# Row-max step of the attention pipeline divided into a VectorE negation step and a TensorE/ScalarE/DMA transpose step, with the schedule rearranged around them

A Trainium2 kernel in raw Bass, reviewed for correctness before it was run.

## The reference

~~~python
import numpy as np
import jax
import jax.numpy as jnp
def _softmax(x, axis=-1):
    return jax.nn.softmax(x, axis=axis)
def _gelu(x):
    return jax.nn.gelu(x, approximate=True)
def _silu(x):
    return jax.nn.silu(x)
def _sigmoid(x):
    return jax.nn.sigmoid(x)
def _layernorm(x, axis=-1, eps=1e-05):
    m = jnp.mean(x, axis=axis, keepdims=True)
    v = jnp.var(x, axis=axis, keepdims=True)
    return (x - m) / jnp.sqrt(v + eps)
def _scatter_add(tgt, idx, src, axis=0):
    return tgt.at[idx].add(src)
def _segment_sum(src, seg, n):
    return jax.ops.segment_sum(src, seg, n)
kernel_name = 'mk_xattn_seq_d2_seqx_r4_98caf2'
def setup_inputs(seed: int=0):
    np.random.seed(seed)
    _w = jnp.asarray
    def _rec_inputs():
        import jax
        import jax.numpy as jnp
        _rk = jax.random.key(seed)
        x = 0.0003765 + 1 * jax.random.normal(jax.random.fold_in(_rk, 1), (16, 256, 256), jnp.float32)
        _lenS = 256 - jax.random.randint(jax.random.fold_in(_rk, 7), (16,), 0, max(1, 256 // 4) + 1, jnp.int32)
        _lenS2 = 256 - jax.random.randint(jax.random.fold_in(_rk, 8), (16,), 0, max(1, 256 // 4) + 1, jnp.int32)
        _ctx_1024P = jax.random.normal(jax.random.fold_in(_rk, 11), (16, 16, 256), jnp.float32)
        _ctx_1024c = jax.random.dirichlet(jax.random.fold_in(_rk, 511), 0.3 * jnp.ones((16,), jnp.float32), (16, 256))
        _ctx_1024t = jnp.einsum('bsk,bkd->bsd', _ctx_1024c, _ctx_1024P)
        _ctx_1024t = _ctx_1024t * jax.lax.rsqrt(jnp.mean(jnp.square(_ctx_1024t)) + 1e-12) * 0.953939
        ctx_1024 = -0.000292821 + 1.00034 * (_ctx_1024t + 0.3 * jax.random.normal(jax.random.fold_in(_rk, 611), (16, 256, 256), jnp.float32))
        _validS = jnp.arange(256)[None, :] < _lenS[:, None]
        _validS2 = jnp.arange(256)[None, :] < _lenS2[:, None]
        _causal = jnp.tril(jnp.ones((256, 256), dtype=bool))
        mask_Bx1x1xS2_if1 = jnp.where(jnp.ones((16, 1, 1, 256), dtype=bool), 1, 0).astype(jnp.int32)
        mask_1x1xSxS_bk0 = jnp.logical_not(jnp.broadcast_to(_validS[0:1, None, None, :], (1, 1, 256, 256)))
        return (x, ctx_1024, mask_Bx1x1xS2_if1, mask_1x1xSxS_bk0)
    x, ctx_1024, mask_Bx1x1xS2_if1, mask_1x1xSxS_bk0 = _rec_inputs()
    def _L0_xattn_setup():
        import jax, jax.numpy as jnp
        import numpy as np
        EMBED = 256
        HEADS = 16
        HEAD_DIM = EMBED // HEADS
        FF = 4 * EMBED
        EPS = 1e-05
        def layernorm(x, g, b):
            mu = jnp.mean(x, axis=-1, keepdims=True)
            var = jnp.mean((x - mu) ** 2, axis=-1, keepdims=True)
            return (x - mu) * jax.lax.rsqrt(var + EPS) * g + b
        key = jax.random.key(seed)
        ks = jax.random.split(key, 16)
        B, S = (2, 512)
        f32 = jnp.float32
        inp = {'value': jax.random.normal(ks[0], (B, S, EMBED), f32), 'key': jax.random.normal(ks[1], (B, S, EMBED), f32), 'query': jax.random.normal(ks[2], (B, S, EMBED), f32), 'mask': jnp.ones((B, 1, 1, S), jnp.int32), 'wv': jax.random.normal(ks[3], (HEAD_DIM, HEAD_DIM), f32) * 0.02, 'wk': jax.random.normal(ks[4], (HEAD_DIM, HEAD_DIM), f32) * 0.02, 'wq': jax.random.normal(ks[5], (HEAD_DIM, HEAD_DIM), f32) * 0.02, 'w_out': jax.random.normal(ks[6], (EMBED, EMBED), f32) * 0.02, 'b_out': jnp.zeros((EMBED,), f32), 'g1': jnp.ones((EMBED,), f32), 'beta1': jnp.zeros((EMBED,), f32), 'w_ff1': jax.random.normal(ks[7], (EMBED, FF), f32) * 0.02, 'b_ff1': jnp.zeros((FF,), f32), 'w_ff2': jax.random.normal(ks[8], (FF, EMBED), f32) * 0.02, 'b_ff2': jnp.zeros((EMBED,), f32), 'g2': jnp.ones((EMBED,), f32), 'beta2': jnp.zeros((EMBED,), f32)}
        return inp
    _L0_xattn_all = _L0_xattn_setup()
    _L0_xattn_in = {k: v for k, v in _L0_xattn_all.items() if k in ('wv', 'wk', 'wq', 'w_out', 'b_out', 'g1', 'beta1', 'w_ff1', 'b_ff1', 'w_ff2', 'b_ff2', 'g2', 'beta2')}
    del _L0_xattn_all
    def _L1_xattn_setup():
        import jax, jax.numpy as jnp
        import numpy as np
        EMBED_DIM = 256
        NUM_HEADS = 16
        HEAD_DIM = EMBED_DIM // NUM_HEADS
        FF_DIM = 1024
        B, T, S = (2, 512, 512)
        LN_EPS = 1e-05
        def _layernorm(x, g, b):
            mu = jnp.mean(x, -1, keepdims=True)
            var = jnp.mean(jnp.square(x - mu), -1, keepdims=True)
            return (x - mu) * jax.lax.rsqrt(var + LN_EPS) * g + b
        def _mha(q_in, k_in, v_in, wq, bq, wk, bk, wv, bv, wo, bo, mask=None):
            Bq, Tq, C = q_in.shape
            Tk = k_in.shape[1]
            Q = (q_in @ wq + bq).reshape(Bq, Tq, NUM_HEADS, HEAD_DIM)
            K = (k_in @ wk + bk).reshape(Bq, Tk, NUM_HEADS, HEAD_DIM)
            V = (v_in @ wv + bv).reshape(Bq, Tk, NUM_HEADS, HEAD_DIM)
            scores = jnp.einsum('bqhd,bkhd->bhqk', Q, K) / np.sqrt(HEAD_DIM)
            if mask is not None:
                scores = jnp.where(mask, scores, -jnp.inf)
            attn = jax.nn.softmax(scores, axis=-1)
            out = jnp.einsum('bhqk,bkhd->bqhd', attn, V).reshape(Bq, Tq, C)
            return out @ wo + bo
        key = jax.random.key(seed)
        ks = jax.random.split(key, 20)
        sd = 1.0 / np.sqrt(EMBED_DIM)
        d = {'x': jax.random.normal(ks[0], (B, T, EMBED_DIM), jnp.float32), 'encoder_outputs': jax.random.normal(ks[1], (B, S, EMBED_DIM), jnp.float32), 'tgt_mask': jnp.tril(jnp.ones((T, T), bool))[None, None]}
        names = ['sa_wq', 'sa_wk', 'sa_wv', 'sa_wo', 'ca_wq', 'ca_wk', 'ca_wv', 'ca_wo']
        for i, n in enumerate(names):
            d[n] = jax.random.normal(ks[2 + i], (EMBED_DIM, EMBED_DIM), jnp.float32) * sd
            d[n.replace('w', 'b')] = jnp.zeros((EMBED_DIM,), jnp.float32)
        d['ff_w1'] = jax.random.normal(ks[10], (EMBED_DIM, FF_DIM), jnp.float32) * sd
        d['ff_b1'] = jnp.zeros((FF_DIM,), jnp.float32)
        d['ff_w2'] = jax.random.normal(ks[11], (FF_DIM, EMBED_DIM), jnp.float32) * (1.0 / np.sqrt(FF_DIM))
        d['ff_b2'] = jnp.zeros((EMBED_DIM,), jnp.float32)
        for i in (1, 2, 3):
            d[f'ln{i}_g'] = jnp.ones((EMBED_DIM,), jnp.float32)
            d[f'ln{i}_b'] = jnp.zeros((EMBED_DIM,), jnp.float32)
        return d
    _L1_xattn_all = _L1_xattn_setup()
    _L1_xattn_in = {k: v for k, v in _L1_xattn_all.items() if k in ('sa_wq', 'sa_bq', 'sa_wk', 'sa_bk', 'sa_wv', 'sa_bv', 'sa_wo', 'sa_bo', 'ca_wq', 'ca_bq', 'ca_wk', 'ca_bk', 'ca_wv', 'ca_bv', 'ca_wo', 'ca_bo', 'ff_w1', 'ff_b1', 'ff_w2', 'ff_b2', 'ln1_g', 'ln1_b', 'ln2_g', 'ln2_b', 'ln3_g', 'ln3_b')}
    del _L1_xattn_all
    return {'x': x, 'ctx_1024': ctx_1024, 'mask_Bx1x1xS2_if1': mask_Bx1x1xS2_if1, 'mask_1x1xSxS_bk0': mask_1x1xSxS_bk0, 'L0_xattn_wv': _L0_xattn_in['wv'], 'L0_xattn_wk': _L0_xattn_in['wk'], 'L0_xattn_wq': _L0_xattn_in['wq'], 'L0_xattn_w_out': _L0_xattn_in['w_out'], 'L0_xattn_b_out': _L0_xattn_in['b_out'], 'L0_xattn_g1': _L0_xattn_in['g1'], 'L0_xattn_beta1': _L0_xattn_in['beta1'], 'L0_xattn_w_ff1': _L0_xattn_in['w_ff1'], 'L0_xattn_b_ff1': _L0_xattn_in['b_ff1'], 'L0_xattn_w_ff2': _L0_xattn_in['w_ff2'], 'L0_xattn_b_ff2': _L0_xattn_in['b_ff2'], 'L0_xattn_g2': _L0_xattn_in['g2'], 'L0_xattn_beta2': _L0_xattn_in['beta2'], 'L1_xattn_sa_wq': _L1_xattn_in['sa_wq'], 'L1_xattn_sa_bq': _L1_xattn_in['sa_bq'], 'L1_xattn_sa_wk': _L1_xattn_in['sa_wk'], 'L1_xattn_sa_bk': _L1_xattn_in['sa_bk'], 'L1_xattn_sa_wv': _L1_xattn_in['sa_wv'], 'L1_xattn_sa_bv': _L1_xattn_in['sa_bv'], 'L1_xattn_sa_wo': _L1_xattn_in['sa_wo'], 'L1_xattn_sa_bo': _L1_xattn_in['sa_bo'], 'L1_xattn_ca_wq': _L1_xattn_in['ca_wq'], 'L1_xattn_ca_bq': _L1_xattn_in['ca_bq'], 'L1_xattn_ca_wk': _L1_xattn_in['ca_wk'], 'L1_xattn_ca_bk': _L1_xattn_in['ca_bk'], 'L1_xattn_ca_wv': _L1_xattn_in['ca_wv'], 'L1_xattn_ca_bv': _L1_xattn_in['ca_bv'], 'L1_xattn_ca_wo': _L1_xattn_in['ca_wo'], 'L1_xattn_ca_bo': _L1_xattn_in['ca_bo'], 'L1_xattn_ff_w1': _L1_xattn_in['ff_w1'], 'L1_xattn_ff_b1': _L1_xattn_in['ff_b1'], 'L1_xattn_ff_w2': _L1_xattn_in['ff_w2'], 'L1_xattn_ff_b2': _L1_xattn_in['ff_b2'], 'L1_xattn_ln1_g': _L1_xattn_in['ln1_g'], 'L1_xattn_ln1_b': _L1_xattn_in['ln1_b'], 'L1_xattn_ln2_g': _L1_xattn_in['ln2_g'], 'L1_xattn_ln2_b': _L1_xattn_in['ln2_b'], 'L1_xattn_ln3_g': _L1_xattn_in['ln3_g'], 'L1_xattn_ln3_b': _L1_xattn_in['ln3_b']}
def reference(x, ctx_1024, mask_Bx1x1xS2_if1, mask_1x1xSxS_bk0, L0_xattn_wv, L0_xattn_wk, L0_xattn_wq, L0_xattn_w_out, L0_xattn_b_out, L0_xattn_g1, L0_xattn_beta1, L0_xattn_w_ff1, L0_xattn_b_ff1, L0_xattn_w_ff2, L0_xattn_b_ff2, L0_xattn_g2, L0_xattn_beta2, L1_xattn_sa_wq, L1_xattn_sa_bq, L1_xattn_sa_wk, L1_xattn_sa_bk, L1_xattn_sa_wv, L1_xattn_sa_bv, L1_xattn_sa_wo, L1_xattn_sa_bo, L1_xattn_ca_wq, L1_xattn_ca_bq, L1_xattn_ca_wk, L1_xattn_ca_bk, L1_xattn_ca_wv, L1_xattn_ca_bv, L1_xattn_ca_wo, L1_xattn_ca_bo, L1_xattn_ff_w1, L1_xattn_ff_b1, L1_xattn_ff_w2, L1_xattn_ff_b2, L1_xattn_ln1_g, L1_xattn_ln1_b, L1_xattn_ln2_g, L1_xattn_ln2_b, L1_xattn_ln3_g, L1_xattn_ln3_b):
    import jax
    import jax.numpy as jnp
    def _L0_xattn_ref(value, key, query, mask, wv, wk, wq, w_out, b_out, g1, beta1, w_ff1, b_ff1, w_ff2, b_ff2, g2, beta2):
        import jax, jax.numpy as jnp
        import numpy as np
        EMBED = 256
        HEADS = 16
        HEAD_DIM = EMBED // HEADS
        FF = 4 * EMBED
        EPS = 1e-05
        def layernorm(x, g, b):
            mu = jnp.mean(x, axis=-1, keepdims=True)
            var = jnp.mean((x - mu) ** 2, axis=-1, keepdims=True)
            return (x - mu) * jax.lax.rsqrt(var + EPS) * g + b
        B, S, E = query.shape
        v = value.reshape(B, -1, HEADS, HEAD_DIM) @ wv
        k = key.reshape(B, -1, HEADS, HEAD_DIM) @ wk
        q = query.reshape(B, -1, HEADS, HEAD_DIM) @ wq
        scores = jnp.einsum('bqhd,bkhd->bhqk', q, k)
        scores = jnp.where(mask == 0, jnp.float32(-1e+20), scores)
        attn = jax.nn.softmax(scores / jnp.sqrt(jnp.float32(EMBED)), axis=-1)
        out = jnp.einsum('bhqk,bkhd->bqhd', attn, v).reshape(B, S, E)
        attention = out @ w_out + b_out
        x = layernorm(attention + query, g1, beta1)
        ff = jax.nn.relu(x @ w_ff1 + b_ff1) @ w_ff2 + b_ff2
        return layernorm(ff + x, g2, beta2)
    def _L1_xattn_ref(x, encoder_outputs, tgt_mask, sa_wq, sa_bq, sa_wk, sa_bk, sa_wv, sa_bv, sa_wo, sa_bo, ca_wq, ca_bq, ca_wk, ca_bk, ca_wv, ca_bv, ca_wo, ca_bo, ff_w1, ff_b1, ff_w2, ff_b2, ln1_g, ln1_b, ln2_g, ln2_b, ln3_g, ln3_b):
        import jax, jax.numpy as jnp
        import numpy as np
        EMBED_DIM = 256
        NUM_HEADS = 16
        HEAD_DIM = EMBED_DIM // NUM_HEADS
        FF_DIM = 1024
        B, T, S = (2, 512, 512)
        LN_EPS = 1e-05
        def _layernorm(x, g, b):
            mu = jnp.mean(x, -1, keepdims=True)
            var = jnp.mean(jnp.square(x - mu), -1, keepdims=True)
            return (x - mu) * jax.lax.rsqrt(var + LN_EPS) * g + b
        def _mha(q_in, k_in, v_in, wq, bq, wk, bk, wv, bv, wo, bo, mask=None):
            Bq, Tq, C = q_in.shape
            Tk = k_in.shape[1]
            Q = (q_in @ wq + bq).reshape(Bq, Tq, NUM_HEADS, HEAD_DIM)
            K = (k_in @ wk + bk).reshape(Bq, Tk, NUM_HEADS, HEAD_DIM)
            V = (v_in @ wv + bv).reshape(Bq, Tk, NUM_HEADS, HEAD_DIM)
            scores = jnp.einsum('bqhd,bkhd->bhqk', Q, K) / np.sqrt(HEAD_DIM)
            if mask is not None:
                scores = jnp.where(mask, scores, -jnp.inf)
            attn = jax.nn.softmax(scores, axis=-1)
            out = jnp.einsum('bhqk,bkhd->bqhd', attn, V).reshape(Bq, Tq, C)
            return out @ wo + bo
        h = _layernorm(x, ln1_g, ln1_b)
        x = x + _mha(h, h, h, sa_wq, sa_bq, sa_wk, sa_bk, sa_wv, sa_bv, sa_wo, sa_bo, tgt_mask)
        h = _layernorm(x, ln2_g, ln2_b)
        x = x + _mha(h, encoder_outputs, encoder_outputs, ca_wq, ca_bq, ca_wk, ca_bk, ca_wv, ca_bv, ca_wo, ca_bo, None)
        h = _layernorm(x, ln3_g, ln3_b)
        ff = jax.nn.relu(h @ ff_w1 + ff_b1) @ ff_w2 + ff_b2
        return x + ff
    x = _L0_xattn_ref(ctx_1024, ctx_1024, x, mask_Bx1x1xS2_if1, L0_xattn_wv, L0_xattn_wk, L0_xattn_wq, L0_xattn_w_out, L0_xattn_b_out, L0_xattn_g1, L0_xattn_beta1, L0_xattn_w_ff1, L0_xattn_b_ff1, L0_xattn_w_ff2, L0_xattn_b_ff2, L0_xattn_g2, L0_xattn_beta2)
    x = _L1_xattn_ref(x, ctx_1024, mask_1x1xSxS_bk0, L1_xattn_sa_wq, L1_xattn_sa_bq, L1_xattn_sa_wk, L1_xattn_sa_bk, L1_xattn_sa_wv, L1_xattn_sa_bv, L1_xattn_sa_wo, L1_xattn_sa_bo, L1_xattn_ca_wq, L1_xattn_ca_bq, L1_xattn_ca_wk, L1_xattn_ca_bk, L1_xattn_ca_wv, L1_xattn_ca_bv, L1_xattn_ca_wo, L1_xattn_ca_bo, L1_xattn_ff_w1, L1_xattn_ff_b1, L1_xattn_ff_w2, L1_xattn_ff_b2, L1_xattn_ln1_g, L1_xattn_ln1_b, L1_xattn_ln2_g, L1_xattn_ln2_b, L1_xattn_ln3_g, L1_xattn_ln3_b)
    return x
_drawn_inputs = setup_inputs
def setup_inputs(seed=0):
    import zlib
    import numpy as np
    out = dict(_drawn_inputs(seed))
    spreads = {'L0_xattn_b_out': (0.0, 0.1),
     'L0_xattn_g1': (1.0, 0.2),
     'L0_xattn_beta1': (0.0, 0.1),
     'L0_xattn_b_ff1': (0.0, 0.1),
     'L0_xattn_b_ff2': (0.0, 0.1),
     'L0_xattn_g2': (1.0, 0.2),
     'L0_xattn_beta2': (0.0, 0.1),
     'L1_xattn_sa_bq': (0.0, 0.345),
     'L1_xattn_sa_bk': (0.0, 2.0),
     'L1_xattn_sa_bv': (0.0, 0.1),
     'L1_xattn_sa_bo': (0.0, 0.1),
     'L1_xattn_ca_bq': (0.0, 0.435),
     'L1_xattn_ca_bk': (0.0, 2.0),
     'L1_xattn_ca_bv': (0.0, 0.1),
     'L1_xattn_ca_bo': (0.0, 0.1),
     'L1_xattn_ff_b1': (0.0, 0.1),
     'L1_xattn_ff_b2': (0.0, 0.1),
     'L1_xattn_ln1_g': (1.0, 0.2),
     'L1_xattn_ln1_b': (0.0, 0.1),
     'L1_xattn_ln2_g': (1.0, 0.2),
     'L1_xattn_ln2_b': (0.0, 0.447),
     'L1_xattn_ln3_g': (1.0, 0.2),
     'L1_xattn_ln3_b': (0.0, 0.1)}
    factors = {'L0_xattn_wv': 3.928,
     'L0_xattn_wk': 48.818,
     'L0_xattn_wq': 50.355,
     'L0_xattn_w_out': 4.007}
    for name, (base, spread) in spreads.items():
        noise = np.random.default_rng([zlib.crc32(name.encode()), seed]).standard_normal(out[name].shape)
        drawn = base * np.exp(spread * noise) if base else spread * noise
        out[name] = jnp.asarray(drawn.astype(out[name].dtype))
    for name, factor in factors.items():
        out[name] = (out[name] * factor).astype(out[name].dtype)
    return out
~~~

## The kernel before

This version passed the check below.

Parts that the change does not touch are left out, as marked.

~~~python
from contextlib import ExitStack
import concourse.bass as bass
from concourse import mybir
ALU = mybir.AluOpType
ACT = mybir.ActivationFunctionType
AX = mybir.AxisListType
F32 = mybir.dt.float32
F32R = mybir.dt.float32r
BF16 = mybir.dt.bfloat16
I32 = mybir.dt.int32
U8 = mybir.dt.uint8
P = 128
B, S, E = 16, 256, 256
H, HD = 16, 16
FF = 1024
LANES = 2
NI = B // LANES
FT = E // P
TT = S // P
NF = FF // P
HALVES, SLOTS = 2, 8
GROUPS = 4
HROWS = 64
R_MASK, R_A, R_B, R_C, R_MAX = 0, 1, 17, 33, 49
K_MAXPASS, K_EXPPASS = 49, 51
EPS = 1e-5
L0_MASKED = -1e20 / 16.0
L1_MASKED = -1e30
ROWS = ["g0", "be0", "g1", "be1", "g2", "be2", "g3", "be3", "g4", "be4",
        "b_res0", "b_ff0", "b_o1", "b_o2", "b_ff1", "bv1", "bv2"]
RI = {n: i for i, n in enumerate(ROWS)}
C_Q, C_K, C_F = 0, 4, 8
NCOLS = 8 + 2 * NF
COSTS = {
    "load": [("sync", 0.9), ("wire", 3.5)], "r0": [("sync", 1.3), ("wire", 2.0)],
    "stq": [("sync", 3.8), ("wire", 2.0)], "stk": [("sync", 3.8), ("wire", 2.0)],
    "tc": [("tensor", 0.6), ("scalar", 0.6), ("vector", 0.7)], "tx": [("tensor", 0.6), ("scalar", 0.6)],
    "th": [("tensor", 0.6), ("scalar", 0.6), ("vector", 0.7)],
    "q": [("tensor", 2.0), ("scalar", 0.9), ("vector", 0.9)], "k": [("tensor", 2.0), ("scalar", 0.9), ("vector", 0.9)],
    "v": [("tensor", 2.0), ("vector", 0.8)], "v0": [("gpsimd", 2.3)], "rx": [("gpsimd", 1.5)],
    "max": [("tensor", 0.4), ("vector", 0.65)],
    "nm": [("vector", 0.6), ("tensor", 0.2), ("scalar", 0.4), ("sync", 1.3), ("wire", 2.0)],
    "exp": [("tensor", 0.4), ("scalar", 0.55)], "pv": [("tensor", 1.6), ("vector", 1.2)],
    "oc": [("vector", 0.7), ("sync", 2.5), ("wire", 2.0)], "o": [("tensor", 2.2), ("vector", 0.7)],
    "ls": [("vector", 1.1), ("gpsimd", 1.0)], "ln": [("vector", 1.8)], "rs": [("gpsimd", 1.5)],
    "ff1": [("tensor", 1.8), ("scalar", 0.9)], "ff2": [("tensor", 8.0), ("vector", 0.7)],
    "store": [("sync", 0.5), ("wire", 3.0)]}
HELD = [(("max0",), ("nm0",), 1), (("max1",), ("nm1",), 1), (("exp",), ("oc",), 1), (("tx", "ff1"), ("q", "ff2"), 1), (("q",), ("stq",), 1), (("k",), ("stk",), 1),
        (("load",), ("rx",), 2)]
ATTENTION_AFTER = {}
LAG = 2
SETUP_LOADS, SETUP_DMAS = 15, 25
SETUP_ACT = 2
SETUP_DVE_CHAIN = 17
SETUP_DVE = SETUP_DVE_CHAIN + 1
def needed(x):
    kind, l, s = x[:3]
    if kind in ("tc", "tx", "v0"):
        return [("load", 0, s)]
    if kind == "rx":
        return [("v0", 0, s)]
    if kind == "th":
        return [("ln", (0, 2, 3, 4)[l], s)]
    if kind == "q":
        return [("th", l, s) if l else ("tx", 0, s)]
    if kind in ("k", "v"):
        return [("th", 1, s)] if l == 1 else [("tc", 0, s)]
    if kind == "stq":
        return [("q", l, s)]
    if kind == "stk":
        return [("k", l, s) if l else ("tc", 0, s)]
    if kind == "max":
        return [("stq", l, s), ("stk", l, s)] + ([("r0", l, s)] if l < 2 else [])
    if kind == "nm":
        return [("max", l, s, x[3], TT - 1, 1, HALVES - 1)]
    if kind == "exp":
        return [("nm", l, s, x[3] // 2)]
    if kind == "pv":
        return [("exp", l, s, x[3], TT - 1, HALVES - 1), ("v", l, s) if l else ("v0", 0, s)]
    if kind == "oc":
        return [("pv", l, s, GROUPS - 1)]
    if kind == "o":
        return [("oc", l, s), [("rx", 0, s), ("rs", 1, s), ("rs", 3, s)][l]]
    if kind == "ls":
        return [(("o", 0, s), ("ff2", 0, s), ("ln", 1, s), ("o", 1, s), ("o", 2, s))[l]]
    if kind == "ln":
        return [("ls", l, s)]
    if kind == "rs":
        return [(("ln", 0, s), ("ln", 1, s), None, ("o", 1, s), ("o", 2, s))[l]]
    if kind == "ff1":
        return [("th", 3 * l, s)]
    if kind == "ff2":
        return [("ff1", l, s, NF // 2 - 1)]
    return [("ff2", 1, s)] if kind == "store" else []
def is_dense(x):
    return x[0] in ("tx", "tc", "q", "k", "v", "nm", "o", "th", "ff1", "ff2")
def name(x):
    return f"{x[0]}{x[3]}" if x[0] in ("max", "nm") else x[0]
def merge(streams):
    clock, done, ring, owner, out = {}, {}, {}, {}, []
# ... lines 101 to 105 left out
    def start(x, m, who):
        needs = [(y, m) for y in needed(x)]
        if x[0] == "max" and x[:3] in ATTENTION_AFTER:
            y, turn = ATTENTION_AFTER[x[:3]]
            needs.append((y, m + turn))
        if any(y in pending for y in needs):
            return None
        if any(name(x) in first and owner.get(n, who // by) != who // by for n, (first, last, by) in enumerate(HELD)):
            return None
        waits = [done.get(y, 0.0) for y in needs] + [clock.get(COSTS[x[0]][0][0], 0.0)]
        return max(waits + [ring.get(ring_of(x), (0.0, 0.0))[0]])
    while pending:
        heads = [(start(*steps[0], who), -left[who], who) for who, steps in enumerate(streams)
                 if steps and start(*steps[0], who) is not None]
        now, _, who = min(heads)
        x, m = streams[who].pop(0)
        for n, (first, last, by) in enumerate(HELD):
            if name(x) in first:
                owner[n] = who // by
            if name(x) in last and owner.get(n) == who // by:
                del owner[n]
        for engine, us in COSTS[x[0]]:
            now = max(now + 0.1, clock.get(engine, 0.0) if engine != "wire" else 0.0) + us
            clock[engine] = now
            left[who] -= us
        done[x, m] = now
        if ring_of(x) in ("dense", "max", "exp", "pv"):
            ring[ring_of(x)] = (ring.get(ring_of(x), (0.0, 0.0))[1], now)
        pending.discard((x, m))
        out.append((x, m))
    return out
def attend(l, s):
    def maxes(hs):
        return [("max", l, s, hs, t, sp, h) for t in range(TT) for sp in range(2) for h in range(HALVES)]
    exps = [("exp", l, s, g, kt, h) for g in range(GROUPS) for kt in range(TT) for h in range(HALVES)]
    for g in range(GROUPS - 1):
        exps.insert(5 * g + 4 + LAG, ("pv", l, s, g))
    beside = [*maxes(1)[4:], ("nm", l, s, 1)] + [None] * len(exps)
    mixed = [x for pair in zip(exps, beside) for x in pair if x]
    return maxes(0) + [("nm", l, s, 0)] + maxes(1)[:4] + mixed + [("pv", l, s, GROUPS - 1), ("oc", l, s)]
def ffn(f, s):
    return [("ff1", f, s, c) for c in range(NF // 2)] + [("ff2", f, s)]
def chain(s, m):
    def of(*steps):
        return [(x, m) for x in steps]
    start = [("tc", 0, s), ("r0", 0, s), ("stk", 0, s), ("tx", 0, s), ("q", 0, s), ("stq", 0, s), ("v0", 0, s)]
    after0 = [("o", 0, s), ("ls", 0, s), ("ln", 0, s), ("rs", 0, s), ("th", 0, s)] + ffn(0, s)
    before1 = [("ls", 1, s), ("ln", 1, s), ("ls", 2, s), ("rs", 1, s), ("ln", 2, s), ("th", 1, s), ("r0", 1, s),
               ("k", 1, s), ("stk", 1, s), ("q", 1, s), ("stq", 1, s), ("v", 1, s)]
    between = [("k", 2, s), ("stk", 2, s), ("v", 2, s), ("o", 1, s), ("ls", 3, s), ("rs", 3, s), ("ln", 3, s),
               ("th", 2, s), ("q", 2, s), ("stq", 2, s)]
    after2 = [("o", 2, s), ("ls", 4, s), ("rs", 4, s), ("ln", 4, s), ("th", 3, s)]
    return (of(*start), of(*attend(0, s), *after0, *before1, *attend(1, s), *between, *attend(2, s)), of(*after2))
def lane_streams(s, turns):
    main, tail = [(("load", 0, s), 0)], [(("rx", 0, s), 0)]
    for m in range(turns):
        start, body, after2 = chain(s, m)
        if m == 0:
            main += start
        main += body
        if m + 1 < turns:
            nxt = chain(s, m + 1)[0]
            cut = len(main) - 20
            main = main[:cut] + [(("load", 0, s), m + 1)] + main[cut:]
            main += nxt[:4] + after2[:1] + nxt[4:] + after2[1:]
        else:
            main += after2
        tail += [(x, m) for x in ffn(1, s) + [("store", 0, s)]]
        if m + 1 < turns:
            tail.append((("rx", 0, s), m + 1))
    return [main, tail]
def steady_order():
    order = merge([stream for s in range(LANES) for stream in lane_streams(s, 7)])
    first = ("max", 2, 0, 0, 0, 0, 0)
    begin, end = order.index((first, STEADY)), order.index((first, STEADY + 1))
    ahead = {x: m - STEADY for x, m in order[begin:end]}
    steps = [x for x, m in order[begin:end]]
    assert len(set(steps)) == len(steps) == len({x for x, m in order}), "not periodic"
    assert set(ahead.values()) == {0, 1}
    return steps, ahead
STEADY = 3
LOOP, AHEAD = steady_order()
N_LOOP = NI - 1
OPENING = [x for x, m in merge([[(x, m) for x, m in stream if m == 0 and AHEAD[x]] for s in range(LANES)
                                for stream in lane_streams(s, 1)])]
CLOSING = [x for x, m in merge([[(x, m) for x, m in stream if not AHEAD[x]] for s in range(LANES)
                                for stream in lane_streams(s, 1)])]
PEELED = OPENING + CLOSING
class Run:
    def __init__(self, steps, i=None):
        self.steps, self.i, self.looped = steps, i, int(i is not None)
        self.at = {x: n for n, x in enumerate(LOOP if self.looped else PEELED)}
    def sequence_number(self, step):
# ... lines 199 to 201 left out
class Signal:
    def __init__(self, peeled, in_loop, steps, inc):
        self.sems, self.inc, self.steps = (peeled, in_loop), inc, steps
        self.order = tuple({x: n + 1 for n, x in enumerate(seq)} for seq in steps)
        self.per = inc * len(steps[1])
    def number(self, run, x):
        return self.order[run.looped][x] - 1
    def sem(self, run):
        return self.sems[run.looped]
    def await_count(self, eng, run, count):
        if run.looped:
            eng.wait_ge(self.sems[1], run.i * self.per + (self.per + count))
        elif count > 0:
            eng.wait_ge(self.sems[0], count)
    def wait(self, eng, run, step, x=None, part=0):
        x = x or step
        count = self.order[run.looped][x] * self.inc - (self.inc - part if part else 0)
# ... lines 219 to 234 left out
def build(nc, x, ctx_in, mask0, mask1, wq_rep, wk_rep, wv_rep, w_out, wqkv, wo, wff1, wff2, rows, cols, ident_in,
          same_slot, same_head, out, masks_dram):
    every = []
    with ExitStack() as ctx:
        def sb(name, shape, dt=F32):
            return ctx.enter_context(nc.sbuf_tensor(name, shape, dt))
        def sem(name):
            return ctx.enter_context(nc.semaphore(name))
        def signal(name, inc, *chosen):
            picked = chosen if len(chosen) == 2 else [[x for x in seq if chosen[0](x)] for seq in (PEELED, LOOP)]
            every.append(Signal(sem(name + "_once"), sem(name), tuple(picked), inc))
            return every[-1]
        def each_lane(name, inc, chosen):
            return [signal(f"{name}{s}", inc, lambda x, s=s: x[2] == s and chosen(x)) for s in range(LANES)]
        def kinds(*names):
            return lambda x: x[0] in names
        dense_ps = ctx.enter_context(nc.psum_tensor("dense_ps", [P, 2, 2, 256], F32))
        max_ps = ctx.enter_context(nc.psum_tensor("max_ps", [P, 2, 2, 256], F32))
        exp_ps = ctx.enter_context(nc.psum_tensor("exp_ps", [P, 2, 2, 256], F32))
        pv_ps = ctx.enter_context(nc.psum_tensor("pv_ps", [P, 2, 512], F32))
# ... lines 255 to 258 left out
        q0_w = sb("q0_w", [P, P])
        row = sb("row", [P, len(ROWS), E])
        col = sb("col", [P, NCOLS])
        ident = sb("ident", [P, P])
# ... lines 263 to 277 left out
        nmT = sb("nmT", [16, 2, S], F32R)
        probs = sb("probs", [P, 2, HALVES * TT * 2, S])
        pv_t = sb("pv_t", [P, 2, S])
        inverse = sb("inverse", [P, 2, S // 32, 1])
        attn_pad = sb("attn_pad", [P, GROUPS, S])
        attn = sb("attn", [P, FT, S])
        res = sb("res", [P, LANES, TT, E])
        y = sb("y", [P, LANES, TT, E])
        z = sb("z", [P, TT, E])
        hx = sb("hx", [P, LANES, TT, E])
        hT = sb("hT", [P, LANES, 2, FT, S], F32R)
        hid = sb("hid", [P, NF, S])
        xT = hid[:, 0:FT, :]
        st = sb("st", [P, LANES, TT, 6])
        mv = sb("mv", [P, LANES, TT, 2])
        rstd = sb("rstd", [P, LANES, TT])
        vare = sb("vare", [P, LANES, TT])
        loaded = each_lane("loaded", 32, kinds("load"))
        dense_full = signal("dense_full", 1, is_dense)
        evacuated = [signal(f"evacuated{b}", 2, dense_full.steps[0][b::2], dense_full.steps[1][b::2])
                     for b in range(2)]
        pool_v = signal("pool_v", 1, kinds("v0"))
        q_stacked = each_lane("q_stacked", 96, kinds("stq"))
        k_stacked = each_lane("k_stacked", 96, kinds("stk"))
        mask_row = each_lane("mask_row", 32, kinds("r0"))
        max_full = signal("max_full", 1, kinds("max"))
        max_taken = signal("max_taken", 1, kinds("max"))
        neg_hi = signal("neg_hi", 2, kinds("nm"))
        neg_lo = signal("neg_lo", 1, kinds("nm"))
        max_rows = [signal(f"max_rows{hs}", 32, lambda x, hs=hs: x[0] == "nm" and x[3] == hs) for hs in range(2)]
        exp_full = signal("exp_full", 1, kinds("exp"))
        probs_ready = signal("probs_ready", 1, kinds("exp"))
        pv_full = signal("pv_full", 1, kinds("pv"))
        pv_turned = signal("pv_turned", 1, kinds("pv"))
        inverted = signal("inverted", 1, kinds("pv"))
        normed = signal("normed", 1, kinds("pv"))
        turned_back = signal("turned_back", 1, kinds("pv"))
        compacted = signal("compacted", 64, kinds("oc"))
        stats_part = signal("stats_part", 1, kinds("ls"))
        stats = signal("stats", 1, kinds("ls"))
        eps_added = signal("eps_added", 1, kinds("ls"))
        rstd_ready = signal("rstd_ready", 1, kinds("ls"))
        scaled = signal("scaled", 1, kinds("ln"))
        ln_done = signal("ln_done", 1, kinds("ln"))
        res_ready = signal("res_ready", 1, kinds("rx", "rs"))
        stored = each_lane("stored", 16, kinds("store"))
        by_dma = [*loaded, *q_stacked, *k_stacked, *mask_row, *max_rows, compacted, *stored]
        assert all(len(sg.steps[1]) % 2 == 0 for sg in (dense_full, max_full, exp_full, pv_full))
        def bank(run, x):
            return dense_full.number(run, x) % 2
        def evac(run, x):
            return evacuated[bank(run, x)]
        def product(run, x):
# ... lines 331 to 350 left out
        def sync_steps(sp, run):
            def hold():
                sp.sem_inc(carrier_sp, 1)
            for step in run.steps:
                kind, l, s = step[:3]
                if kind == "load":
                    dense_full.wait_last(sp, run, step, kinds("tx"))
                    hold()
                    pool_v.wait_last(sp, run, step)
                    hold()
                    res_ready.wait_last(sp, run, step, kinds("rx"))
                    hold()
                    b = run.sequence_number(step)
# ... lines 364 to 367 left out
                elif kind == "r0":
                    exp_full.wait_last(sp, run, step, lambda x: x[2] == s)
                    hold()
                    src = masks_dram[bass.ds(run.sequence_number(step), 1)] if l == 0 else masks_dram[B:B + 1]
                    for h in range(HALVES):
                        sp.dma_start(k_stack[HROWS * h:HROWS * h + 1, s].bitcast(F32),
                                     src.rearrange("a (o k) -> a o k", o=1).to_broadcast([1, SLOTS, S])
                                     ).then_inc(mask_row[s].sem(run), 16)
                elif kind in ("stq", "stk"):
                    key = ("q" if kind == "stq" else "k", l, s)
                    if kind == "stk" and l == 0:
                        key = ("tc", 0, s)
                    evac(run, key).wait(sp, run, step, key)
# ... lines 381 to 402 left out
                elif kind == "oc":
                    turned_back.wait(sp, run, step, ("pv", l, s, GROUPS - 1))
                    hold()
                    dense_full.wait_last(sp, run, step, kinds("o"))
                    hold()
                    for j in range(4):
                        sp.dma_start(attn[64 * (j % 2):64 * (j % 2) + 64, j // 2, :],
                                     attn_pad[32 * j:32 * j + HD]).then_inc(compacted.sem(run), 16)
                elif kind == "store":
                    evac(run, ("ff2", 1, s)).wait(sp, run, step, ("ff2", 1, s))
                    hold()
                    b = run.sequence_number(step)
# ... lines 415 to 419 left out
        def pool_steps(pool, run):
            def hold():
                pool.sem_inc(carrier, 1)
            for step in run.steps:
                kind, l, s = step[:3]
                if kind == "v0":
                    loaded[s].wait(pool, run, step, ("load", 0, s))
                    hold()
                    pv_full.wait_last(pool, run, step, lambda x: x[2] == s)
# ... lines 429 to 435 left out
                elif kind == "rx":
                    evac(run, ("ff2", 1, s)).wait(pool, run, step, ("ff2", 1, s))
                    hold()
                    loaded[s].wait(pool, run, step, ("load", 0, s))
                    hold()
                    for t in range(TT):
# ... lines 442 to 462 left out
        def scalar_steps(act, run):
            for step in run.steps:
# ... lines 465 to 490 left out
                elif kind == "th":
                    nc.scalar.activation(hT[:, s, 0], d, ACT.Copy).then_inc(ev, 1)
                elif kind == "ff1":
                    for f in range(2):
                        m = 2 * step[3] + f
                        c = C_F + l * NF + m
                        last = nc.scalar.activation(hid[:, m], d[:, f], ACT.Relu, bias=col[:, c:c + 1])
                    last.then_inc(ev, 2)
                elif kind == "exp":
                    g, kt, h = step[3:]
                    exp_full.wait(act, run, step)
                    if kt == 0 and h == 0:
                        pv_full.wait_ago(act, run, ("pv", l, s, g), 2)
                    nc.scalar.activation(probs[:, g % 2, 4 * h + 2 * kt:4 * h + 2 * kt + 2],
                                         exp_ps[:, exp_full.number(run, step) % 2], ACT.Exp
                                         ).then_inc(probs_ready.sem(run), 1)
        def vector_steps(dve, run):
# ... lines 508 to 523 left out
            for step in run.steps:
# ... lines 525 to 539 left out
                        c = (C_Q if kind == "q" else C_K) + (l - 1) * FT
                        for f in range(FT):
                            last = nc.vector.scalar_tensor_tensor(dst[:, 1, f], d[:, f], col[:, c + f:c + f + 1],
                                                                  dst[:, 0, f].bitcast(F32), ALU.add, ALU.subtract)
                        last.then_inc(ev.sem(run), 1)
                elif kind == "th":
                    ev.wait(dve, run, step, part=1)
                    nc.vector.tensor_tensor(hT[:, s, 1], d, hT[:, s, 0].bitcast(F32), ALU.subtract
                                            ).then_inc(ev.sem(run), 1)
                elif kind == "v":
                    dense_full.wait(dve, run, step)
                    for t in range(TT):
                        last = nc.vector.tensor_tensor(
                            v_ones[:, s, t, :, 0:HD], d[:, t].rearrange("p (h e) -> p h e", h=H),
                            row[:, RI[f"bv{l}"]].rearrange("p (h e) -> p h e", h=H), ALU.add)
                    last.then_inc(ev.sem(run), 2)
                elif kind == "max":
                    hs, t, sp_, h = step[3:]
                    max_full.wait(dve, run, step)
                    if t == 0 and sp_ == 0 and h == 0:
                        neg_lo.wait_last(dve, run, step, lambda x: x[3] == hs)
                    c = 4 * h + 2 * sp_
                    nc.vector.tensor_reduce(m_tok[:, hs, t, c:c + 2], max_ps[:, max_full.number(run, step) % 2],
                                            AX.X, ALU.max).then_inc(max_taken.sem(run), 1)
                elif kind == "nm":
                    hs = step[3]
                    max_taken.wait(dve, run, step, ("max", l, s, hs, TT - 1, 1, HALVES - 1))
                    dense_full.wait_last(dve, run, step, lambda x: x[0] == "nm" and x[3] == hs)
                    for t in range(TT):
                        v4 = nm_tok[:, hs, t, 0:16].rearrange("p (h c k) -> p c h k", h=2, c=2)
                        m4 = m_tok[:, hs, t].rearrange("p (h k) -> p h k", h=2)
                        hi = v4[:, 0].bitcast(F32R)
                        if l == 1:
                            ins = nc.vector.tensor_scalar(hi, m4, -1.0, nan_col[:, t:t + 1], ALU.mult, ALU.add)
                        else:
                            ins = nc.vector.tensor_scalar(hi, m4, -1.0, None, ALU.mult)
                        ins.then_inc(neg_hi.sem(run), 1)
                    neg_hi.wait(dve, run, step)
                    for t in range(TT):
                        v4 = nm_tok[:, hs, t, 0:16].rearrange("p (h c k) -> p c h k", h=2, c=2)
                        m4 = m_tok[:, hs, t].rearrange("p (h k) -> p h k", h=2)
                        last = nc.vector.scalar_tensor_tensor(v4[:, 1], m4, -1.0, v4[:, 0], ALU.mult, ALU.subtract)
                    last.then_inc(neg_lo.sem(run), 1)
                elif kind == "pv":
                    n = pv_full.number(run, step) % 2
                    before = ("pv", l, s, step[3] - 1) if step[3] else None
                    pv_full.wait(dve, run, step)
                    hold()
                    turned_back.wait_ago(dve, run, step, 2)
# ... lines 589 to 594 left out
                    if before:
                        turn_back(before)
                elif kind == "oc":
                    normalise(("pv", l, s, GROUPS - 1))
                    turn_back(("pv", l, s, GROUPS - 1))
                elif kind == "o" or kind == "ff2":
                    dense_full.wait(dve, run, step)
                    res_ready.wait(dve, run, step, {("o", 0): ("rx", 0, s), ("ff2", 0): ("rs", 0, s),
                                                    ("o", 1): ("rs", 1, s), ("o", 2): ("rs", 3, s),
                                                    ("ff2", 1): ("rs", 4, s)}[kind, l])
                    if kind == "o":
                        stored[s].wait_last(dve, run, step)
                    nc.vector.tensor_tensor(y[:, s], d, res[:, s], ALU.add).then_inc(ev.sem(run), 2)
                elif kind == "ls":
                    src = {0: ("o", 0, s), 1: ("ff2", 0, s), 2: ("ln", 1, s), 3: ("o", 1, s), 4: ("o", 2, s)}[l]
                    if l == 2:
                        ln_done.wait(dve, run, step, src)
# ... lines 612 to 638 left out
        def tensor_steps(pe, run):
            def split_product(ps, w, mov):
                for n, (a, b) in enumerate([(0, 0), (1, 0), (0, 1)]):
                    for k in range(FT):
                        mm = nc.tensor.matmul(ps, w(a, k), mov(b, k), start=(n == 0 and k == 0),
                                              stop=(n == 2 and k == FT - 1))
                return mm
            for step in run.steps:
                kind, l, s = step[:3]
                def ready(key):
                    if not (is_dense(step) and bank(run, key) == bank(run, step)):
                        evac(run, key).wait(pe, run, step, key)
                if is_dense(step):
                    d = product(run, step)
                    evac(run, step).wait_ago(pe, run, step)
                if kind in ("tc", "tx", "th"):
                    if kind == "th":
                        ln_done.wait(pe, run, step, ("ln", {0: 0, 1: 2, 2: 3, 3: 4}[l], s))
                        src = hx[:, s]
                    else:
                        loaded[s].wait(pe, run, step, ("load", 0, s))
                        src = ctx_tok if kind == "tc" else x_tok
                    for f in range(FT):
                        for t in range(TT):
                            mm = nc.tensor.transpose(d[:, f, P * t:P * t + P], src[:, t, P * f:P * f + P], ident[:])
                    mm.then_inc(dense_full.sem(run), 1)
                elif kind == "q" and l == 0:
                    ready(("tx", 0, s))
                    for f in range(FT):
                        mm = nc.tensor.matmul(d[:, f], q0_w[:], xT[:, f], start=True, stop=True)
                    mm.then_inc(dense_full.sem(run), 1)
                elif kind in ("q", "k"):
                    w = 3 * (l - 1) + (kind == "k")
                    own = kind == "q" or l == 1
                    ready(("th", l, s) if own else ("tc", 0, s))
                    src = hT[:, s] if own else ctxT[:, s]
                    for f in range(FT):
                        mm = split_product(d[:, f], lambda a, k: qkv_w[:, w, a, k, P * f:P * f + P],
                                           lambda b, k: src[:, b, k])
                    mm.then_inc(dense_full.sem(run), 1)
                elif kind == "v":
                    w = 3 * (l - 1) + 2
                    src = hT[:, s] if l == 1 else ctxT[:, s]
                    for t in range(TT):
                        mm = split_product(d[:, t], lambda a, k: src[:, a, k, P * t:P * t + P],
                                           lambda b, k: qkv_w[:, w, b, k])
                    mm.then_inc(dense_full.sem(run), 1)
                elif kind == "nm":
                    neg_lo.wait(pe, run, step)
                    dd = d.rearrange("p a q -> p (a q)")
                    for t in range(TT):
                        mm = nc.tensor.transpose(dd[:, P * t:P * t + P], nm_tok[:, step[3], t], ident[:])
                    mm.then_inc(dense_full.sem(run), 1)
                elif kind == "o":
                    compacted.wait(pe, run, step, ("oc", l, s))
                    for t in range(TT):
                        for k in range(FT):
                            mm = nc.tensor.matmul(d[:, t], attn[:, k, P * t:P * t + P], o_w[:, l, k],
                                                  start=(k == 0), stop=(k == FT - 1))
                    mm.then_inc(dense_full.sem(run), 1)
                elif kind == "ff1":
                    if step[3] == 0:
                        ready(("th", 0 if l == 0 else 3, s))
                    for f in range(2):
                        m = 2 * step[3] + f
                        mm = split_product(d[:, f], lambda a, k: ff1_w[:, l, a, k, P * m:P * m + P],
                                           lambda b, k: hT[:, s, b, k])
                    mm.then_inc(dense_full.sem(run), 1)
                elif kind == "ff2":
                    last_two = [("ff1", l, s, c) for c in range(NF // 2 - 2, NF // 2)]
                    if bank(run, last_two[0]) != bank(run, last_two[1]):
                        ready(last_two[0])
                    ready(last_two[1])
                    for t in range(TT):
                        for k in range(NF):
                            mm = nc.tensor.matmul(d[:, t], hid[:, k, P * t:P * t + P], ff2_w[:, l, k],
                                                  start=(k == 0), stop=(k == NF - 1))
                    mm.then_inc(dense_full.sem(run), 1)
                elif kind == "max":
                    hs, t, sp_, h = step[3:]
                    if hs == 0 and t == 0 and sp_ == 0 and h == 0:
                        q_stacked[s].wait(pe, run, step, ("stq", l, s))
                        k_stacked[s].wait(pe, run, step, ("stk", l, s))
                        if l < 2:
                            mask_row[s].wait(pe, run, step, ("r0", l, s))
                    n = max_full.number(run, step) % 2
                    max_taken.wait_ago(pe, run, step, 2)
                    for k in range(2):
                        slot = 4 * hs + 2 * sp_ + k
                        if l == 1:
                            nc.tensor.matmul(max_ps[:, n, k], ident_bf[:], bias_qk[:, t], start=True, stop=False)
                        rows_ = slice(HROWS * h, HROWS * h + K_MAXPASS)
                        mm = nc.tensor.matmul(max_ps[:, n, k], q_stack[rows_, s, slot, P * t:P * t + P],
                                              k_stack[rows_, s, slot], start=(l != 1), stop=True)
                    mm.then_inc(max_full.sem(run), 1)
                elif kind == "exp":
                    g, kt, h = step[3:]
                    if g % 2 == 0 and kt == 0 and h == 0:
                        max_rows[g // 2].wait(pe, run, step, ("nm", l, s, g // 2))
                    n = exp_full.number(run, step) % 2
                    probs_ready.wait_ago(pe, run, step, 2)
                    for k in range(2):
                        slot = 2 * g + k
                        if l == 1:
                            nc.tensor.matmul(exp_ps[:, n, k], ident_bf[:], bias_kq[:, kt], start=True, stop=False)
                        rows_ = slice(HROWS * h, HROWS * h + K_EXPPASS)
                        mm = nc.tensor.matmul(exp_ps[:, n, k], k_stack[rows_, s, slot, P * kt:P * kt + P],
                                              q_stack[rows_, s, slot], start=(l != 1), stop=True)
                    mm.then_inc(exp_full.sem(run), 1)
                elif kind == "pv":
                    g = step[3]
                    probs_ready.wait(pe, run, step, ("exp", l, s, g, TT - 1, HALVES - 1))
                    if g == 0:
                        if l == 0:
                            pool_v.wait(pe, run, step, ("v0", 0, s))
                        else:
                            ready(("v", l, s))
                    n = pv_full.number(run, step) % 2
                    pv_turned.wait_ago(pe, run, step, 2)
                    for kt in range(TT):
                        for j in range(4):
# ... lines 760 to 767 left out
        with nc.Block() as block:
# ... lines 769 to 827 left out
            def _(dve):
# ... lines 829 to 855 left out
                for n, (hi, lo, src, k, scale) in enumerate(splits):
                    dve.wait_ge(s_hi, n + 1)
                    nc.vector.scalar_tensor_tensor(lo, stage[:, n % 2, 0:k * src.shape[1]], scale, hi.bitcast(F32),
                                                   ALU.mult, ALU.subtract).then_inc(s_lo, 1)
                dve.wait_ge(s_lo, len(splits))
                dve.sem_inc(s_dve, 1)
                dve.wait_ge(s_act, SETUP_ACT)
# ... lines 863 to 865 left out
            @block.tensor
            def _(pe):
                pe.wait_ge(s_const, 16 * SETUP_LOADS)
                pe.wait_ge(s_dve, SETUP_DVE_CHAIN - 1)
                nc.tensor.matmul(dense_ps[:, 0, 0, 0:P], z[0:HD, 0, 0:P], z[0:HD, 0, P:2 * P], start=True, stop=True)
                for t in range(FT):
# ... lines 872 to 877 left out
                last.then_inc(s_pe, 1)
                pe.wait_ge(s_act, SETUP_ACT)
                pe.wait_ge(s_dve, SETUP_DVE)
                pe.wait_ge(s_const, 16 * SETUP_DMAS)
                pe.wait_ge(primed, 1)
                tensor_steps(pe, opening)
        with nc.Block() as block:
# ... lines 885 to 901 left out
            @block.tensor
            def _(pe):
                with pe.Fori(0, N_LOOP) as i:
                    tensor_steps(pe, Run(LOOP, i))
        with nc.Block() as block:
# ... lines 907 to 919 left out
            @block.tensor
            def _(pe):
                tensor_steps(pe, closing)
def kernel(**inputs):
# ... lines 924 to 935 left out
    ins = {
# ... lines 937 to 940 left out
        "wq_rep": _np.tile(a[L0 + "wq"].T, (1, s)),
        "wk_rep": _np.repeat(a[L0 + "wk"].T, s, axis=1),
        "wv_rep": _np.tile(_np.repeat(_np.repeat(a[L0 + "wv"].T, g, 0), g, 1), (j, j)),
# ... lines 944 to 964 left out
    for name, v in ins.items():
        arrays[f"in_{name}"] = _np.ascontiguousarray(v)
        ap[name] = nc.dram_tensor(f"in_{name}", v.shape, _mybir.dt.from_np(v.dtype), kind="ExternalInput").ap()
    out = nc.dram_tensor("out_0", (16, 256, 256), _mybir.dt.float32, kind="ExternalOutput").ap()
    masks = nc.dram_tensor("masks_dram", (17, 256), _mybir.dt.float32, kind="Internal").ap()
# ... lines 970 to 976 left out
~~~

## The change

The old `nm` step did everything between the last row maximum and the max rows in `q_stack`: negate and split on VectorE, transpose on TensorE, evacuate on ScalarE, DMA on sync. The change moves the VectorE part into its own step `ng`. The static scheduler can then place three maxima of the second half between the negation and its transpose, so that TensorE has work instead of waiting for VectorE. `neg_hi` and `neg_lo` now count `ng` steps, and the TensorE wait names the matching `ng`.

~~~diff
--- before.py
+++ after.py
@@ -38,16 +38,16 @@
     "th": [("tensor", 0.6), ("scalar", 0.6), ("vector", 0.7)],
     "q": [("tensor", 2.0), ("scalar", 0.9), ("vector", 0.9)], "k": [("tensor", 2.0), ("scalar", 0.9), ("vector", 0.9)],
     "v": [("tensor", 2.0), ("vector", 0.8)], "v0": [("gpsimd", 2.3)], "rx": [("gpsimd", 1.5)],
     "max": [("tensor", 0.4), ("vector", 0.65)],
-    "nm": [("vector", 0.6), ("tensor", 0.2), ("scalar", 0.4), ("sync", 1.3), ("wire", 2.0)],
+    "ng": [("vector", 0.6)], "nm": [("tensor", 0.2), ("scalar", 0.4), ("sync", 1.3), ("wire", 2.0)],
     "exp": [("tensor", 0.4), ("scalar", 0.55)], "pv": [("tensor", 1.6), ("vector", 1.2)],
     "oc": [("vector", 0.7), ("sync", 2.5), ("wire", 2.0)], "o": [("tensor", 2.2), ("vector", 0.7)],
     "ls": [("vector", 1.1), ("gpsimd", 1.0)], "ln": [("vector", 1.8)], "rs": [("gpsimd", 1.5)],
     "ff1": [("tensor", 1.8), ("scalar", 0.9)], "ff2": [("tensor", 8.0), ("vector", 0.7)],
     "store": [("sync", 0.5), ("wire", 3.0)]}
-HELD = [(("max0",), ("nm0",), 1), (("max1",), ("nm1",), 1), (("exp",), ("oc",), 1), (("tx", "ff1"), ("q", "ff2"), 1), (("q",), ("stq",), 1), (("k",), ("stk",), 1),
-        (("load",), ("rx",), 2)]
+HELD = [(("max0",), ("nm0",), 1), (("max1",), ("nm1",), 1), (("exp",), ("oc",), 1),
+        (("tx", "ff1"), ("q", "ff2"), 1), (("q",), ("stq",), 1), (("k",), ("stk",), 1), (("load",), ("rx",), 2)]
 ATTENTION_AFTER = {}
 LAG = 2
 SETUP_LOADS, SETUP_DMAS = 15, 25
 SETUP_ACT = 2
@@ -70,10 +70,12 @@
     if kind == "stk":
         return [("k", l, s) if l else ("tc", 0, s)]
     if kind == "max":
         return [("stq", l, s), ("stk", l, s)] + ([("r0", l, s)] if l < 2 else [])
+    if kind == "ng":
+        return [("max", l, s, x[3], TT - 1, 1, HALVES - 1)]
     if kind == "nm":
-        return [("max", l, s, x[3], TT - 1, 1, HALVES - 1)]
+        return [("ng", l, s, x[3])]
     if kind == "exp":
         return [("nm", l, s, x[3] // 2)]
     if kind == "pv":
         return [("exp", l, s, x[3], TT - 1, HALVES - 1), ("v", l, s) if l else ("v0", 0, s)]
@@ -139,11 +141,13 @@
         return [("max", l, s, hs, t, sp, h) for t in range(TT) for sp in range(2) for h in range(HALVES)]
     exps = [("exp", l, s, g, kt, h) for g in range(GROUPS) for kt in range(TT) for h in range(HALVES)]
     for g in range(GROUPS - 1):
         exps.insert(5 * g + 4 + LAG, ("pv", l, s, g))
-    beside = [*maxes(1)[4:], ("nm", l, s, 1)] + [None] * len(exps)
+    second = maxes(1)
+    beside = [*second[6:], ("ng", l, s, 1), None, ("nm", l, s, 1)] + [None] * len(exps)
     mixed = [x for pair in zip(exps, beside) for x in pair if x]
-    return maxes(0) + [("nm", l, s, 0)] + maxes(1)[:4] + mixed + [("pv", l, s, GROUPS - 1), ("oc", l, s)]
+    return (maxes(0) + [("ng", l, s, 0)] + second[:3] + [("nm", l, s, 0)] + second[3:6] + mixed
+            + [("pv", l, s, GROUPS - 1), ("oc", l, s)])
 def ffn(f, s):
     return [("ff1", f, s, c) for c in range(NF // 2)] + [("ff2", f, s)]
 def chain(s, m):
     def of(*steps):
@@ -301,10 +305,10 @@
         k_stacked = each_lane("k_stacked", 96, kinds("stk"))
         mask_row = each_lane("mask_row", 32, kinds("r0"))
         max_full = signal("max_full", 1, kinds("max"))
         max_taken = signal("max_taken", 1, kinds("max"))
-        neg_hi = signal("neg_hi", 2, kinds("nm"))
-        neg_lo = signal("neg_lo", 1, kinds("nm"))
+        neg_hi = signal("neg_hi", 2, kinds("ng"))
+        neg_lo = signal("neg_lo", 1, kinds("ng"))
         max_rows = [signal(f"max_rows{hs}", 32, lambda x, hs=hs: x[0] == "nm" and x[3] == hs) for hs in range(2)]
         exp_full = signal("exp_full", 1, kinds("exp"))
         probs_ready = signal("probs_ready", 1, kinds("exp"))
         pv_full = signal("pv_full", 1, kinds("pv"))
@@ -560,9 +564,9 @@
                         neg_lo.wait_last(dve, run, step, lambda x: x[3] == hs)
                     c = 4 * h + 2 * sp_
                     nc.vector.tensor_reduce(m_tok[:, hs, t, c:c + 2], max_ps[:, max_full.number(run, step) % 2],
                                             AX.X, ALU.max).then_inc(max_taken.sem(run), 1)
-                elif kind == "nm":
+                elif kind == "ng":
                     hs = step[3]
                     max_taken.wait(dve, run, step, ("max", l, s, hs, TT - 1, 1, HALVES - 1))
                     dense_full.wait_last(dve, run, step, lambda x: x[0] == "nm" and x[3] == hs)
                     for t in range(TT):
@@ -683,9 +687,9 @@
                         mm = split_product(d[:, t], lambda a, k: src[:, a, k, P * t:P * t + P],
                                            lambda b, k: qkv_w[:, w, b, k])
                     mm.then_inc(dense_full.sem(run), 1)
                 elif kind == "nm":
-                    neg_lo.wait(pe, run, step)
+                    neg_lo.wait(pe, run, step, ("ng", l, s, step[3]))
                     dd = d.rearrange("p a q -> p (a q)")
                     for t in range(TT):
                         mm = nc.tensor.transpose(dd[:, P * t:P * t + P], nm_tok[:, step[3], t], ident[:])
                     mm.then_inc(dense_full.sem(run), 1)
~~~

## The check

The check is the build for the chip, then a run in the instruction-level simulator with its race detector on. The run must end, and the outputs must be finite and agree with the reference within bounds. The ways it can end:

A. it passes
B. a data race: two accesses to the same memory (SBUF, PSUM or DRAM) that nothing orders, a PSUM bank conflict among them
C. a semaphore race: a wait that different increments can meet, or an increment or clear that is not ordered with a wait and can change what the wait sees
D. deadlock or hang: instructions wait on each other for ever, whether the build finds the cycle, the simulator stops, or the run times out
E. NaN or inf turns up in an output or on the way
F. wrong values: finite, but they differ from the reference by more than the check allows
G. a read of memory that was never written or still holds another tile's data, or an access out of bounds
H. the build refuses the kernel: no space, an operand or instruction that the hardware rules do not allow, or a check of the builder such as low-precision accumulation
I. the chip stops the program with an error

## The review, before the run

**`nm_tok` (VectorE writes in `ng`, TensorE reads in `nm`).** This is the one handoff whose code changed.
- Read after write: `neg_lo.wait(pe, run, step, ("ng", l, s, step[3]))`. `neg_lo` is now built over `kinds("ng")`, so the key is in its order table. `needed` puts `ng` before `nm`.
- If the loop cut falls between the two, the wait names an explicit step, as `evac(...).wait(..., key)` does elsewhere. The wrapped count is still non-negative through `run.i * self.per + (self.per + count)`.
- Write after read: `ng` keeps `dense_full.wait_last(... x[0] == "nm" and x[3] == hs)`. Between `ng` and its `nm`, no other `ng` with the same `hs` can be scheduled. It would need its `max` steps first, and `HELD` keeps `max0` to `nm0` and `max1` to `nm1` with one lane.

**`m_tok`.** `max` writes it and `ng` reads it, both on VectorE. The first `max` of a half waits with `neg_lo.wait_last(... x[3] == hs)`, and every `ng` tuple has `hs` at index 3. `ng` waits on `max_taken` for the last of its eight maxima. The hi-to-lo dependency keeps `neg_hi.wait(dve, run, step)`, with `step` now an `ng` in that signal. The Trainium skill's page "VectorE: DVE Perf Modes" says program order alone does not make such a read safe, so keeping this wait matters.

**Counts.** Two lanes, three layers and two halves give 12 `ng` and 12 `nm` per trip. `neg_hi` therefore gains 24 and `neg_lo` 12, as before. `max_rows` stays on `nm`, 32 per step. `is_dense` still lists `nm` and not `ng`, so bank parity and the even-length assertions hold. The `ng` branch uses neither `d` nor `ev`.

**Order inside `attend`.** There are 8 maxima, `ng0`, 3 maxima, `nm0`, 3 maxima, then the mixed part. `beside` holds 2 maxima, `ng1`, `None`, `nm1`, so all eight second maxima appear once. `nm1` follows entry 4 of `exps`. Group 2's first exp is entry 9, after the inserted `pv0`. The exp wait on `max_rows[g // 2]` therefore always points backwards.

**Scheduler locks.** A lane now asks for `max1` while still holding `max0`. The acquisition order is max0, max1, exp, and a holder of a later lock never needs an earlier one in the same attention. No cycle follows.

**The `load` position.** `cut = len(main) - 20` counts from the end of `attend(2)`. It used to fall before the fourth exp and now falls just before `ng1`. The lane holds the `max1` and exp locks at either place. The other lane can reach its `rx` without them. The `load` waits are unaffected.

**Engine deadlock.** Each engine walks the same linear order, and the new waits name earlier steps, so no cross-engine cycle appears.

**`q_stack` and PSUM.** Max matmuls read rows 0 to 48 of each half, while the max rows start at `R_MAX = 49`. The `nm0` DMA may overlap second-half maxima, as it already did. `max_ps` keeps `max_taken.wait_ago(pe, run, step, 2)`. The dense ring keeps its evacuation wait, so TensorE and its readers stay off one bank, which the Trainium skill's "PSUM — Partial Sum Buffer" page requires.

**Numerics and layout.** Operands, dtypes and formulas are identical. Nothing new is read uninitialised.

**Least trusted place.** The regenerated static order deserves the least trust. `steady_order` must still be periodic, and `OPENING` and `CLOSING` are merged with an empty `owner`. A cut inside lane 1's second half could leave its `ng1` or `nm1` without a lock in `CLOSING`. Lane 0 must issue eight first-half maxima and `ng0`, about 6 us in the model, before touching `max1`, so lane 1's few remaining steps should come first. A residual risk is an omitted line that still uses an `nm` key with `neg_lo` or `neg_hi`; the visible uses are all converted.

Chances: A 82%, B 5%, C 3%, D 3%, E 1%, F 2%, G 1%, H 3%, I 0%.

Forecast: A.

## The result

The version passed the check.

## Which parts matter

Each of these was run through the same check:

- the change without its part at lines 48 to 49 (from `HELD = [(("max0",), ("nm0",), 1), (("max1",), ("nm1",), 1), (("exp",),`) of the kernel before: passed the check

## Why

**Shape of the result.** The version passed. The one part run separately left out the edit to `HELD`, and that passed too. That edit only wraps the list differently; its seven tuples are the same on both sides. The run shows the edit is neutral and says nothing about the rest of the change, so the account below rests on the code and on the pass of the whole.

**`nm_tok`, VectorE to TensorE.** In code order `ng` writes the tile and `nm` transposes it.
- TensorE is held by `neg_lo.wait(pe, run, step, ("ng", l, s, step[3]))`. `neg_lo` is now built over `kinds("ng")`, and VectorE raises it after the last low-half instruction of each `ng`. The awaited number is therefore the position of that `ng` among the `ng` steps.
- A small slip would be to leave the old `neg_lo.wait(pe, run, step)`. `count = self.order[run.looped][x]` would then look up an `nm` step in a table of `ng` steps, and the trace would stop with a key error (not run).

**`nm_tok`, used again.** `ng` waits with `dense_full.wait_last(dve, run, step, lambda x: x[0] == "nm" and x[3] == hs)`.
- By its name and its uses, this reaches only an `nm` earlier in the order. It protects the tile only if no second `ng` of the same half is placed between an `ng` and its `nm`.
- Within one merged order `HELD` gives that protection: `(("max0",), ("nm0",), 1)` and its `max1` twin release at `nm`, not at `ng`. An `ng` needs eight maxima of its half, and these need the lock.
- Releasing at `ng` would let the other lane overwrite `nm_tok[:, hs]` before TensorE had read it, with no wait naming that read (not run).

**The cut of the loop.** `LOOP` begins at lane 0's first `max0` of layer 2. Lane 0 can take that step only when no other stream owns the `max0` lock. So no `ng0`/`nm0` pair spans the cut in the steady order. A `max1` pair of lane 1 might; whether it does is not shown, and if it does, `CLOSING` is merged without its lock. The code that wraps such counts is in lines left out, but the same form with an explicit key already served `evac`.

**`m_tok`.** The first maximum of a half waits with `neg_lo.wait_last(dve, run, step, lambda x: x[3] == hs)`. Every `ng` tuple carries `hs` at index 3. The three `max1` steps placed between `ng0` and `nm0` write `m_tok[:, 1]`, while `ng0` read `m_tok[:, 0]`.

**Counts.** Two lanes, three layers and two halves give 12 `ng` and 12 `nm` per trip. `neg_hi` rises by 24, `neg_lo` by 12, and each of the two `max_rows` signals by 6 × 32 = 192, as before. `ng` is not in `is_dense`, so the dense ring keeps its length, and the assertion on even lengths held.

**Order.** All eight second maxima appear: three, three, then two in `beside`. `nm1` stands after entry 4 of `exps`, and group 2 first uses its rows at entry 9.

**Locks.** A lane now takes `max1` while holding `max0`, and, as before, `exp` while holding `max1`. Among these three locks the order is always the same, so they form no cycle by themselves. Had every stream been blocked, `min(heads)` would have failed on an empty list. The build finished, so `merge` completed for the steady order, the opening and the closing.

**Not settled.** The generated order itself is not shown, nor is the code of `wait_last`, nor the ScalarE and sync code for `nm`. No run shows whether the split saves time.

## On a chip

The pass covers the order as built, but it does not show that TensorE waits less, because the microsecond figures in `COSTS` are the kernel's own model and no timing was shown. On a chip the `neg_hi` wait between the two VectorE passes is still the ordering to rely on: the Trainium skill's page "VectorE: DVE Perf Modes" reports stale reads between consecutive VectorE instructions with no semaphore between them. It also reports that one instruction in between removed them, and here one stands between each high-half write and its read, but it adds that the compiler still treats such a read as needing a semaphore. The code keeps that wait, and nothing in the changed lines points to a chip-only fault.

## The review in hindsight

The forecast of A was right. The deciding step was on reuse of `nm_tok`: the review saw that `dense_full.wait_last` alone is not enough and that `HELD` keeps `max0` to `nm0` and `max1` to `nm1` with one lane. Its check of the key in `neg_lo`'s table, its count of 12 and 12, and its placing of the `load` cut just before `ng1` also hold against the code.

One looseness is real. The review says flatly that no other `ng` of the same half "can be scheduled" between an `ng` and its `nm`. It later admits that `CLOSING` is merged with an empty `owner`, and answers that gap, for lane 1's second half, with a modelled time of about 6 us. For the first half a firmer argument was in the code: the loop is cut at lane 0's own first `max0`, so that lock is free there. Only a `max1` pair could span the cut. The review's doubt was thus correctly aimed: it names lane 1's second half alone, though it does not give this reason for leaving out the first. It did not affect the letter.

## What to carry to other kernels

When one scheduled step is split in two, follow each semaphore to the half that now raises it, and check that every wait names a step of that half. Then check that any lock or buffer ownership runs to the last reader of the buffer and not merely to its writer; here `HELD` still ends at `nm`, and the version passed. Where a loop is cut out of a longer order, ask which ownership can span the cut, since here the peeled parts are merged starting with none.
